# Two gated cross-attention and feed-forward layers with FP4 and INT8 quantisation

A Trainium2 kernel in raw Bass, and a series of changes to it. Each change is traced through the code, then its result is given.

The kernel runs in four parts: `prepare` loads and quantises the weights, `project` forms the projections, `attend` computes the first layer's softmax attention, and `feed` does the rest over 16 units of 256 tokens. Each part gives every engine that it uses its own instruction stream, and `attend` and `feed` are software pipelines in which step i works on unit i - d at stage d, with unrolled steps before and after a `Fori` loop. Tensors are double-buffered by parity `p` where stages overlap, while PSUM tensors such as `w_ps` are shared by several stages. A `Lane` is a semaphore that counts the instructions of one stage: `wait` asks for a mark inside a unit, and `before` asks that a number of whole units be finished.

## The inputs

The reference program's inputs, by name, type and shape:

~~~text
x: float32 [8, 512, 256]
ctx_1024: float32 [8, 512, 256]
g_xattn: float32 [2]
g_ffn: float32 [2]
L0_xattn_Wq: float32 [256, 256]
L0_xattn_bq: float32 [256]
L0_xattn_Wk: float32 [256, 256]
L0_xattn_bk: float32 [256]
L0_xattn_Wv: float32 [256, 256]
L0_xattn_bv: float32 [256]
L0_xattn_Wo: float32 [256, 256]
L0_xattn_bo: float32 [256]
L0_ffn_w_gate: float32 [704, 256]
L0_ffn_w_up: float32 [704, 256]
L0_ffn_w_down: float32 [256, 704]
L1_xattn_Wq: float32 [256, 256]
L1_xattn_bq: float32 [256]
L1_xattn_Wk: float32 [256, 256]
L1_xattn_bk: float32 [256]
L1_xattn_Wv: float32 [256, 256]
L1_xattn_bv: float32 [256]
L1_xattn_ln_gamma: float32 [256]
L1_xattn_ln_beta: float32 [256]
L1_ffn_weight: float32 [256, 256]
L1_ffn_bias: float32 [256]
~~~

## The kernel

This version passes the check below. Parts that the changes do not touch are left out, as marked.

~~~python
import numpy as np
from contextlib import ExitStack
import concourse.bass as bass
from concourse import mybir
F32 = mybir.dt.float32
F16 = mybir.dt.float16
BF16 = mybir.dt.bfloat16
U32 = mybir.dt.uint32
ALU = mybir.AluOpType
ACT = mybir.ActivationFunctionType
AX_X = mybir.AxisListType.X
P = 128
B, T, D = 8, 512, 256
H, DK = 16, 16
F = 704
KEEP = int(T * 0.9)
DROP = T - KEEP
TT = T // P
DC = D // P
FB = 16
FC = -(-F // P)
FL = F - (FC - 1) * P
NEG = -1.0e30
ROUND = 1.5 * 2.0 ** 23
LN_EPS = 1e-5
FIRST = 3
W_LIFT = 64.0
class Lane:
    def __init__(self, book, name, step=1):
        self.book, self.name, self.step = book, name, step
        self.sem = book.sem(name)
        self.per = book.plan.get(name, {}).get("", 1)
        self.open = None
    def begin(self, eng, u):
        self.eng, self.u, self.n, self.open = eng, u, 0, {}
        return self
    def do(self, ins):
        ins.then_inc(self.sem, self.step)
        self.n += 1
        return ins
    def last(self):
        self.eng.wait_ge(self.sem, (self.u * self.per + self.n) * self.step)
    def mark(self, name):
        self.open[name] = self.n
    def end(self):
        self.open[""] = self.n
        known = self.book.seen.setdefault(self.name, self.open)
        assert known == self.open, (self.name, known, self.open)
    def at(self, name, u):
        plan = self.book.plan.get(self.name, {})
        return (u * self.per + plan.get(name, 1)) * self.step
class Book:
    def __init__(self, nc, ctx, plan):
        self.nc, self.ctx, self.plan, self.seen, self.lanes = nc, ctx, plan, {}, {}
    def sem(self, name):
        return self.ctx.enter_context(self.nc.semaphore("s_" + name))
# ... lines 57 to 59 left out
    def wait(self, eng, where, u=0):
        name, _, mark = where.partition(".")
        if isinstance(u, int) and u < 0:
            return
        eng.wait_ge(self.lanes[name].sem, self.lanes[name].at(mark, u))
    def before(self, eng, name, u):
        ln = self.lanes[name]
        if not (isinstance(u, int) and u == 0):
            eng.wait_ge(ln.sem, u * ln.per * ln.step)
    def settle(self, eng):
        eng.nop(nofuse=True)
def fp4_grid(ln, e, src, tmp, small, lift=1.0):
    q, m, grid = tmp
    amax, inv, sc, s_hi, s_lo = small
    wide = inv.unsqueeze(2).to_broadcast([P, src.shape[1], FB])
    ln.do(e.tensor_reduce(amax, src, AX_X, ALU.max, apply_absolute_value=True))
    ln.last()
    ln.do(e.tensor_scalar(sc, amax, 1.0 / 6.0, 1e-12, ALU.mult, ALU.max))
    ln.last()
    ln.do(e.reciprocal(inv, sc))
    ln.do(e.tensor_scalar(s_hi.bitcast(U32), sc.bitcast(U32), 0xFFFFC000, None, ALU.bitwise_and))
    ln.last()
    ln.do(e.tensor_tensor(q, src, wide, ALU.mult))
    ln.do(e.tensor_tensor(s_lo, sc, s_hi, ALU.subtract))
    ln.last()
    ln.do(e.tensor_scalar(m.bitcast(U32), q.bitcast(U32), 0x7F800000, None, ALU.bitwise_and))
    if lift != 1.0:
        ln.do(e.tensor_scalar(s_hi, s_hi, lift, None, ALU.mult))
        ln.do(e.tensor_scalar(s_lo, s_lo, lift, None, ALU.mult))
    ln.last()
    ln.do(e.tensor_scalar(m, m, 1.0, ROUND / 2, ALU.max, ALU.mult))
    ln.last()
    ln.do(e.tensor_tensor(q, q, m, ALU.add))
    ln.last()
    ln.do(e.tensor_tensor(grid, q, m, ALU.subtract))
def fp4_parts(ln, e, grid, small, hi, lo):
    for part, s in ((hi, small[3]), (lo, small[4])):
        ln.do(e.tensor_tensor(part, grid, s.unsqueeze(2).to_broadcast([P, grid.shape[1], FB]), ALU.mult))
def blocks(x):
    return x.rearrange("p c (n d) -> p (c n) d", d=FB)
def build(nc, a, out, plan):
    nc.disable_value_cache = True
    ctx = ExitStack()
    with ctx:
        bk = Book(nc, ctx, plan)
        def sb(name, shape, dt, scope=ctx):
            return scope.enter_context(nc.sbuf_tensor(name, shape, dt))
        def dram(name, shape, dt):
            return nc.dram_tensor(name, shape, dt, kind="Internal").ap()
# ... lines 109 to 133 left out
def prepare(nc, bk, a, g):
    ident, ident16, wt, wq1, cols, rows, gate = (g[n] for n in "ident ident16 wt wq1 cols rows gate".split())
    wo = g["wo"]
    wgu, wdn, w8, bqw, blk = (g[n] for n in "wgu wdn w8 bqw blk".split())
    lane, wait = bk.lane, bk.wait
    with ExitStack() as sc:
        def sb(name, shape, dt):
            return sc.enter_context(nc.sbuf_tensor(name, shape, dt))
        wn = sb("wn", [P, 6, DC, D], F32)
        w8n = sb("w8n", [P, DC, D], F32)
        gn = sb("gn", [P, 2 * FC, D], F32)
        dn = sb("dn", [P, DC, F], F32)
        q = sb("fq", [P, 2 * FC * D], F32)
        m = sb("fm", [P, 2 * FC * D], F32)
        grid = sb("fg", [P, 2 * FC * D], BF16)
        s4 = [sb(f"fs{n}", [P, 2 * FC * D // FB], F32) for n in range(5)]
        ghl = sb("ghl", [P, 2, 2 * FC, D], F16)
        dhl = sb("dhl", [P, 2, DC, F], F16)
        ones = sb("ones_p", [P, P], F32)
        graw = sb("graw", [P, 4], F32)
        brow, brow2 = sb("brow", [1, 2, D], F32), sb("brow2", [1, 2, D], F32)
        m8 = sb("m8", [P, DC, 3], F32)
        w8q = sb("w8q", [P, DC, D], F32)
        diag = sb("diag", [P, DC, P], F32)
        bank = [sc.enter_context(nc.psum_tensor(f"pp{n}", [P, 512], F32)) for n in range(4)]
        bank16 = [sc.enter_context(nc.psum_tensor(f"pq{n}", [P, 1024], F16)) for n in range(4)]
        s_w = bk.sem("w")
        s_v = bk.sem("vec")
        s_q = bk.sem("qw")
        po, dv, ac, pe = lane("p0pool"), lane("p0dve"), lane("p0act"), lane("p0pe")
        po2 = lane("p0b")
# ... lines 165 to 169 left out
        def _(e):
            for n, name in enumerate(names):
                e.dma_start(wn[:, n], a[name].rearrange("(c p) i -> p c i", p=P)).then_inc(s_w, 16)
            e.dma_start(wq1[:, :, :], a["L1_xattn_Wq"].rearrange("(c p) i -> p c i", p=P)).then_inc(s_w, 16)
            e.dma_start(w8n[:, :, :], a["L1_ffn_weight"].rearrange("(c p) i -> p c i", p=P)).then_inc(s_w, 16)
            for n, name in enumerate(["L0_xattn_bq", "L0_xattn_bk"]):
                e.dma_start(brow[:, n], a[name].unsqueeze(0)).then_inc(s_v, 16)
            for n, name in enumerate(["L1_xattn_bq", "L1_xattn_bk"]):
                e.dma_start(cols[:, 2 + n], a[name].rearrange("(c p) -> p c", p=P),
                            allow_slow_non_contiguous=True).then_inc(s_v, 16)
            for n, name in enumerate(["L0_xattn_bv", "L1_xattn_bv", "L0_xattn_bo", "L1_xattn_ln_gamma",
                                      "L1_xattn_ln_beta"]):
                e.dma_start(rows[:, n], a[name].partition_broadcast(P)).then_inc(s_v, 16)
            e.dma_start(rows[:, 6], a["L1_ffn_bias"].partition_broadcast(P)).then_inc(s_v, 16)
            for n, name in enumerate(["g_xattn", "g_ffn"]):
                e.dma_start(graw[:, 2 * n:2 * n + 2], a[name].partition_broadcast(P)).then_inc(s_v, 16)
            wait(e, "p0pool.zero")
            for n, name in enumerate(["L0_ffn_w_gate", "L0_ffn_w_up"]):
                e.dma_start(gn[:, n * FC:n * FC + FC - 1],
                            a[name][0:(FC - 1) * P].rearrange("(c p) i -> p c i", p=P)).then_inc(s_q, 16)
                e.dma_start(gn[0:last, n * FC + FC - 1], a[name][(FC - 1) * P:F]).then_inc(s_q, 16)
            e.dma_start(dn[:, :, :], a["L0_ffn_w_down"].rearrange("(c p) i -> p c i", p=P)).then_inc(s_q, 16)
        @block.gpsimd
        def _(e):
            po.begin(e, 0)
            po.do(e.memset(gn[:, FC - 1], 0.0))
            po.do(e.memset(gn[:, 2 * FC - 1], 0.0))
            po.mark("zero")
            po.do(e.memset(ident[:, :], 0.0))
            po.do(e.memset(ident16[:, :], 0.0))
            po.do(e.memset(ones[:, :], 1.0))
            po.do(e.memset(blk[:, :], 0.25))
            po.last()
            for x in (ident, ident16):
                po.do(e.affine_select(out=x[:, :], in_=x[:, :], compare_op=ALU.not_equal, fill=1.0,
                                      base=0, pattern=[[-1, P]], channel_multiplier=1))
            bv = blk[:, :].rearrange("p (n d) -> p n d", d=DK)
            po.do(e.affine_select(out=bv, in_=bv, compare_op=ALU.is_ge, fill=0.0,
                                  base=0, pattern=[[-DK, P // DK], [0, DK]], channel_multiplier=1))
            po.last()
            po.do(e.affine_select(out=bv, in_=bv, compare_op=ALU.is_ge, fill=0.0,
                                  base=DK - 1, pattern=[[DK, P // DK], [0, DK]], channel_multiplier=-1))
            po.mark("const")
            po.end()
# ... lines 214 to 318 left out
        def _(e):
# ... lines 320 to 336 left out
            for c in range(DC):
                dv.do(e.tensor_scalar(w8q[:, c], w8n[:, c], m8[:, c, 2:3], ROUND, ALU.mult, ALU.add))
                dv.do(e.tensor_scalar(diag[:, c], ident[:, :], m8[:, c, 1:2], None, ALU.mult))
            dv.last()
            dv.do(e.tensor_scalar(w8q[:, :, :], w8q[:, :, :], ROUND, 127.0, ALU.subtract, ALU.min))
            dv.last()
            dv.do(e.tensor_scalar(w8q[:, :, :], w8q[:, :, :], -128.0, None, ALU.max))
            dv.mark("w8")
            for c in range(DC):
                dv.do(e.tensor_scalar(bqw[:, c], ones[:, :], cols[:, 2, c:c + 1], None, ALU.mult))
            wait(e, "p0act.gate")
            dv.do(e.tensor_scalar(rows[:, 2], rows[:, 2], gate[:, 0:1], None, ALU.mult))
            dv.do(e.tensor_scalar(rows[:, 3:5], rows[:, 3:5], gate[:, 1:2], None, ALU.mult))
            dv.do(e.tensor_scalar(rows[:, 6], rows[:, 6], gate[:, 3:4], None, ALU.mult))
            wait(e, "p0pe.w8")
            dv.do(e.tensor_copy(w8[:, :, :].rearrange("p c n -> p (c n)"), bank[2][:, :]))
            wait(e, "p0pe.ws")
            dv.do(e.tensor_scalar(rows[:, 5], bank[3][:, 0:D], gate[:, 3:4], None, ALU.mult))
            e.wait_ge(s_q, 16 * 5)
            dv.last()
            def quant(src, hi, lo):
                nb = src.shape[1]
                tmp = [x[:, 0:nb * FB].rearrange("p (n d) -> p n d", d=FB) for x in (q, m, grid)]
                small = [x[:, 0:nb] for x in s4]
                fp4_grid(dv, e, src, tmp, small, lift=W_LIFT)
                dv.last()
                fp4_parts(dv, e, tmp[2], small, hi, lo)
            quant(blocks(gn[:, :, :]), *[blocks(ghl[:, k]) for k in range(2)])
            dv.mark("fp4g")
            dv.last()
            quant(blocks(dn[:, :, :]), *[blocks(dhl[:, k]) for k in range(2)])
            dv.mark("fp4d")
            dv.end()
def layernorm_stats(ln, e, x, st, mv, ve):
    n = x.shape[1]
    for t in range(n):
        ln.do(e.bn_stats(st[:, t], x[:, t]))
    ln.last()
    ln.book.settle(e)
    for t in range(n):
        ln.do(e.bn_aggr(mv[:, t], st[:, t]))
    ln.last()
    ln.do(e.tensor_scalar(ve, mv[:, :, 1], LN_EPS, None, ALU.add))
def rsqrt_guess(ln, e, y, t, ve):
    ln.do(e.activation(t, ve, ACT.Ln))
# ... lines 382 to 392 left out
def project(nc, bk, a, g):
# ... lines 394 to 398 left out
    with ExitStack() as sc:
        def sb(name, shape, dt=F32, n=2):
            return [sc.enter_context(nc.sbuf_tensor(f"{name}{i}", shape, dt)) for i in range(n)]
        x_in, c_in = sb("x_in", [P, TT, D]), sb("c_in", [P, TT, D])
        st, mv = sb("st", [P, TT, 6]), sb("mv", [P, TT, 2])
        ve, rs, tmp = sb("ve", [P, TT]), sb("rs", [P, TT]), sb("tmp", [P, TT])
        tl = sb("tl", [P, TT])
        xn = sb("xn", [P, TT, D])
        xT, cT = sb("xT", [P, DC, T]), sb("cT", [P, DC, T])
        q_p, k_p = sb("q_p", [P, 2, DC, T], F16), sb("k_p", [P, 2, DC, T], F16)
        v_s, m_s = sb("v_s", [P, TT, D]), sb("m_s", [P, DC * D + D])
        gram, x1, rb = sb("gram", [P, DC, D]), sb("x1", [P, DC, D]), sb("rb", [P, D])
        c1, c1w = sb("c1", [P, DC]), sb("c1w", [P, DC, P])
        kvt, kvs = sb("kvt", [P, DC, P]), sb("kvs", [P, DC, P])
        ones = sc.enter_context(nc.sbuf_tensor("ones_c", [P, P], F32))
        psT = sc.enter_context(nc.psum_tensor("psT", [P, 4, 512], F32))
        psP = sc.enter_context(nc.psum_tensor("psP", [P, 4, 512], F32))
        s_one = bk.sem("one1")
        for p in range(2):
            lane(f"ld{p}", 16)
            lane(f"ln{p}")
            lane(f"rs{p}")
            lane(f"pe{p}")
            lane(f"dv{p}")
            lane(f"ac{p}")
            lane(f"st{p}", 16)
        L = bk.lanes
        block = sc.enter_context(nc.Block())
        def turns(e, body):
            body(0)
            with e.Fori(1, B // 2) as j:
                body(j)
        @block.sync
        def _(e):
            def load(j, p):
                ln = L[f"ld{p}"].begin(e, j)
                bk.before(e, f"ln{p}", j)
                bk.before(e, f"pe{p}", j)
                bk.settle(e)
                for dst, src in ((x_in[p], a["x"]), (c_in[p], a["ctx_1024"])):
                    ln.do(e.dma_start(dst[:, :, :], src[2 * j + p].rearrange("(c p) d -> p c d", p=P)))
                ln.end()
            def store(j, p):
                ln = L[f"st{p}"].begin(e, j)
                b = 2 * j + p
                wait(e, f"dv{p}.q", j)
                bk.settle(e)
                for w in range(3):
                    ln.do(e.dma_start(q_scr[b].rearrange("c w d h t -> w (d h) c t")[w], q_p[p][:, w // 2]))
                wait(e, f"dv{p}.k", j)
                bk.settle(e)
                for w in range(3):
                    ln.do(e.dma_start(k_scr[b].rearrange("c w d h t -> w (d h) c t")[w], k_p[p][:, w % 2]))
                wait(e, f"dv{p}.v", j)
                bk.settle(e)
                ln.do(e.dma_start(v_scr[b], v_s[p][:, :, :]))
                wait(e, f"dv{p}.m", j)
                wait(e, f"ac{p}.m", j)
                bk.settle(e)
                ln.do(e.dma_start(m_scr[b], m_s[p][:, :]))
                ln.end()
            bk.settle(e)
            for p in range(2):
                load(0, p)
            with e.Fori(0, B // 2 - 1) as j:
                for p in range(2):
                    store(j, p)
                    load(j + 1, p)
            for p in range(2):
                store(B // 2 - 1, p)
            for p in range(2):
                bk.before(e, f"st{p}", B // 2)
        @block.tensor
        def _(e):
            e.wait_ge(s_one, 1)
            def body(j):
                for p in range(2):
                    o, oj = 1 - p, j + p
                    ln = L[f"pe{p}"].begin(e, j)
                    wait(e, f"ln{p}.xn", j)
                    bk.before(e, f"ac{o}", oj)
                    for c in range(DC):
# ... lines 481 to 534 left out
                    ln.mark("x1")
                    wait(e, f"dv{p}.x1", j)
                    for jc in range(DC):
                        for ic in range(DC):
# ... lines 539 to 556 left out
        def _(e):
# ... lines 558 to 577 left out
            def take(j, p):
# ... lines 579 to 598 left out
                ln.mark("c1w")
                wait(e, f"pe{p}.x1", j)
                for c in range(DC):
                    ln.do(e.scalar_tensor_tensor(out=x1[p][:, c], in0=rows[:, BV1], scalar=c1[p][:, c:c + 1],
# ... lines 603 to 619 left out
                ln.end()
            def body(j):
                norm(j, 0)
                norm(j, 1)
                take(j, 0)
                take(j, 1)
            turns(e, body)
        @block.scalar
        def _(e):
            e.preload_act_table_set("natural_log_exp_and_others")
            def guess(j, p):
                ln = L[f"rs{p}"].begin(e, j)
                wait(e, f"ln{p}.var", j)
                rsqrt_guess(ln, e, rs[p][:, :], tl[p][:, :], ve[p][:, :])
                ln.end()
            def take(j, p):
                ln = L[f"ac{p}"].begin(e, j)
                bk.before(e, f"st{p}", j)
                wait(e, f"pe{p}.xT", j)
                ln.do(e.activation(xT[p][:, :, :], psT[:, 0:2], ACT.Copy))
                ln.mark("xT")
                for w, bank, dst, bias in (("q", 0, q_p, cols[:, 0]), ("k", 2, k_p, cols[:, 1])):
                    wait(e, f"pe{p}.{w}", j)
                    for c in range(DC):
                        ln.do(e.activation(dst[p][:, 0, c], psP[:, bank + c], ACT.Identity, bias=bias[:, c:c + 1]))
                    ln.mark(w)
                wait(e, f"pe{p}.gram", j)
                ln.do(e.activation(gram[p][:, :, :].rearrange("p c n -> p (c n)"), psP[:, 2], ACT.Copy))
                ln.mark("gram")
                wait(e, f"pe{p}.m", j)
                ln.do(e.activation(m_s[p][:, 0:DC * D], psP[:, 3], ACT.Copy))
                ln.mark("m")
                ln.end()
            def body(j):
                guess(j, 0)
                guess(j, 1)
                take(j, 0)
                take(j, 1)
            turns(e, body)
def attend(nc, bk, g):
# ... lines 660 to 662 left out
    HU = H // 2
    NP = HU // 2
    UNITS = 2 * B
    STEPS = HU * TT
    LEAD = 6
    KA, KB = 3 * DK, 3 * DK + 3
    with ExitStack() as sc:
        def sb(name, shape, dt=F32, n=2):
            return [sc.enter_context(nc.sbuf_tensor(f"{name}{i}", shape, dt)) for i in range(n)]
# ... lines 672 to 683 left out
        ps_a = sc.enter_context(nc.psum_tensor("ps_a", [P, 2, 512], F32))
        ps_b = sc.enter_context(nc.psum_tensor("ps_b", [P, 2, 512], F32))
        ps_v = sc.enter_context(nc.psum_tensor("ps_v", [P, 512], F32))
        ps_r = sc.enter_context(nc.psum_tensor("ps_r", [P, 1024], F16))
        ps_s = sc.enter_context(nc.psum_tensor("ps_s", [P, 512], F32))
        ps_m = sc.enter_context(nc.psum_tensor("ps_m", [P, 512], F32))
        s_set = bk.sem("set2")
        for p in range(2):
            lane(f"lx{p}", 16)
# ... lines 693 to 700 left out
        block = sc.enter_context(nc.Block())
        def col(s):
            h = s // TT
            n = h % 2 * NP + h // 2
            return slice(n, n + 1)
        class At:
            def __init__(self, j, k):
                self.j, self.p = j + k // 2, k % 2
        def turns(e, step):
            def at_of(i):
                return lambda d: At(0, i - d) if 0 <= i - d < UNITS else None
            for i in range(2 * FIRST):
                step(at_of(i))
            with e.Fori(FIRST, UNITS // 2 - 1) as j:
                for k in range(2):
                    step(lambda d, k=k: At(j, k - d))
            for i in range(UNITS - 2, UNITS + 4):
                step(at_of(i))
        def nxt(at):
            u = at(-1)
            return u
        @block.sync
        def _(e):
# ... lines 724 to 749 left out
            def leave(u):
# ... lines 751 to 754 left out
                ln.end()
            e.wait_ge(s_set, 3)
            load(At(0, 0), 0)
            def step(at):
                if at(0):
                    load(at(0), 1)
                if at(3):
                    leave(at(3))
                if at(1):
                    values(at(1))
                if at(-1):
                    load(at(-1), 0)
                if at(0):
                    place(at(0))
# ... lines 769 to 772 left out
        def _(e):
            for p in range(2):
                e.memset(k_st[p][:, :, :], 1.0).then_inc(s_set, 1)
            e.memset(vw[:, :, :], 0.0).then_inc(s_set, 1)
        @block.tensor
        def _(e):
# ... lines 779 to 867 left out
        def _(e):
            def step(at):
# ... lines 870 to 896 left out
                for s in range(STEPS):
# ... lines 898 to 904 left out
                    if s == STEPS // 2 and w:
                        assert not todo
                        weigh = L[f"vw{w.p}"].begin(e, w.j)
                        e.wait_ge(s_set, 3)
                        wait(e, f"pk{w.p}.mask", w.j)
                        wait(e, f"lv{w.p}.", w.j)
# ... lines 911 to 947 left out
        def _(e):
            e.preload_act_table_set("natural_log_exp_and_others")
            def step(at):
                a, b = at(0), at(1)
                if a:
                    ea = L[f"ea{a.p}"].begin(e, a.j)
                    bk.before(e, f"vr{a.p}", a.j)
                if b:
                    eb = L[f"eb{b.p}"].begin(e, b.j)
                for s in range(STEPS + LEAD):
                    if a and s < STEPS:
                        wait(e, f"va{a.p}.{s}", a.j)
                        if s >= 2:
                            wait(e, f"ea{a.p}.{s - 2}", a.j)
                        else:
                            bk.before(e, f"ea{1 - a.p}", a.j + a.p)
                        ea.do(e.activation(junk[s % 2][:, :], ps_a[:, s % 2], ACT.Exp,
                                           bias=nmax[a.p][:, s % TT, col(s)],
                                           accum_out=tot[a.p][:, s % TT, col(s)]))
                        ea.mark(str(s))
                    if a and s == STEPS:
                        er = L[f"er{a.p}"].begin(e, a.j)
                        ea.last()
                        er.do(e.activation(lnt[a.p][:, :, :], tot[a.p][:, :, :], ACT.Ln))
                        er.end()
                    n = s - LEAD
                    if b and 0 <= n:
                        h, t = n // TT, n % TT
                        if t == 0 and not (isinstance(b.j, int) and b.j == 0):
                            wait(e, f"p{'wx'[h >= HU // 2]}{b.p}.{h}", b.j - 1)
                        wait(e, f"pb{b.p}.{n}", b.j)
                        eb.do(e.activation(prob[b.p][:, h, t], ps_b[:, n % 2], ACT.Exp,
                                           accum_out=csum[b.p][:, t, h:h + 1]))
                        eb.mark(str(n))
                if a:
                    ea.end()
                if b:
                    eb.end()
            turns(e, step)
def feed(nc, bk, a, out, g):
    ident, ident16, wo, rows, gate, wgu, wdn, w8 = (g[n] for n in "ident ident16 wo rows gate wgu wdn w8".split())
    c_scr, m_scr = g["c_scr"], g["m_scr"]
    BO, GAM, BET, WS8, B8 = 2, 3, 4, 5, 6
    lane, wait, L = bk.lane, bk.wait, bk.lanes
    N = 2
    U = N * P
    UNITS = B * T // U
    LAST = 4
    GB, HB = N * D // FB, N * F // FB
    with ExitStack() as sc:
        def sb(name, shape, dt=F32, n=2):
            return [sc.enter_context(nc.sbuf_tensor(f"{name}{i}", shape, dt)) for i in range(n)]
        res = sb("res", [P, UNITS, N, D], n=1)[0]
        x_in, att = sb("x3_in", [P, N, D]), sb("att3", [P, DC, U])
        mat = sb("mat", [P, DC * D + D])
        xb = sb("xb", [P, N, D])
        st = [sb(f"st3{k}", [P, N, 6]) for k in range(4)]
        mv = [sb(f"mv3{k}", [P, N, 2]) for k in range(4)]
        ve, rs, tm = ([sb(f"{x}{k}", [P, N]) for k in range(4)] for x in ("ve3", "rs3", "tm3"))
        half = sb("half", [P, N], n=1)[0]
        gcol = sb("gcol", [P, 1], n=1)[0]
        xn, xq, xm = (sb(x, [P, N, D], n=1)[0] for x in ("xn3", "xq3", "xm3"))
        xg = sb("xg3", [P, N, D], BF16)
        xs = [sb(f"xs3{k}", [P, GB]) for k in range(5)]
        xh = sb("xh3", [P, 2, N, D], F16)
        xT = sb("xT3", [P, 2, DC, U], F16)
        sil, hid = sb("sil", [P, N, F]), sb("hid", [P, N, F], n=1)[0]
        hq, hm = sb("hq", [P, N, F], n=1)[0], sb("hm", [P, N, F], n=1)[0]
        hg = sb("hg", [P, N, F], BF16)
        hs = [sb(f"hs{k}", [P, HB]) for k in range(5)]
        hh = sb("hh", [P, 2, N, F], F16)
        hT = sb("hT", [P, FC, 2, U], F16)
        dec, decT, db = sb("dec", [P, N, D]), sb("decT", [P, DC, U]), sb("db", [P, N, D])
        y, n4, o_a = (sb(x, [P, N, D], n=1)[0] for x in ("y3", "n43", "o_a"))
        z, zg, rb, r4, ob, o_b = (sb(x, [P, N, D]) for x in ("z3", "zg3", "rb3", "r43", "ob3", "o_b"))
        am8, sc8, iv8 = (sb(x, [P, N]) for x in ("am8", "sc8", "iv8"))
        q8, q8T = sb("q8", [P, N, D], F16), sb("q8T", [P, DC, U], F16)
        gu = sc.enter_context(nc.psum_tensor("gu", [P, 4, 512], F32))
        tr16 = sc.enter_context(nc.psum_tensor("tr16", [P, 1024], F16))
        tr32 = sc.enter_context(nc.psum_tensor("tr32", [P, 512], F32))
        w_ps = sc.enter_context(nc.psum_tensor("w_ps", [P, 512], F32))
        o_ps = sc.enter_context(nc.psum_tensor("o_ps", [P, 512], F32))
        s_half, s_col = bk.sem("half"), bk.sem("col")
        HALF_F = F // 2
        for p in range(2):
            for n in ("ldx", "ldm", "sto"):
                lane(f"{n}{p}", 16)
            for n in ("t0", "t1", "t2", "t3", "t4",
                      "t4q", "t3d", "t1x",
                      "a1x", "a1s", "a2h", "a3", "a4",
                      "v0", "v1", "v2", "v3", "v4",
                      "g0", "g1", "g2", "g3"):
                lane(f"{n}{p}")
        block = sc.enter_context(nc.Block())
        class At:
            def __init__(self, j, k):
                self.j, self.p, self.n = j + k // 2, k % 2, 2 * j + k
                self.oj = self.j + self.p
        def turns(e, step):
            def at_of(i):
                return lambda d: At(0, i - d) if 0 <= i - d < UNITS else None
            for i in range(2 * FIRST):
                step(at_of(i))
            with e.Fori(FIRST, UNITS // 2 - 1) as j:
                for k in range(2):
                    step(lambda d, k=k: At(j, k - d))
            for i in range(UNITS - 2, UNITS + LAST):
                step(at_of(i))
        @block.sync
        def _(e):
            def load(u):
                p, j = u.p, u.j
                ln = L[f"ldx{p}"].begin(e, j)
                bk.before(e, f"g0{p}", j)
                bk.settle(e)
                bk.before(e, f"t0{p}", j)
                bk.settle(e)
                ln.do(e.dma_start(x_in[p][:, :, :], a["x"][j, p * U:p * U + U].rearrange("(c p) d -> p c d", p=P)))
                for c in range(DC):
                    ln.do(e.dma_start(att[p][:, c], c_scr[c, j][:, p * U:p * U + U]))
                ln.end()
            def step(at):
                if at(4):
                    u = at(4)
                    s = L[f"sto{u.p}"].begin(e, u.j)
                    wait(e, f"v4{u.p}.", u.j)
                    bk.settle(e)
                    s.do(e.dma_start(out[u.j, u.p * U:u.p * U + U].rearrange("(c p) d -> p c d", p=P),
                                     o_b[u.p][:, :, :]))
                    s.end()
                if at(2):
                    u = at(2)
                    m = L[f"ldm{u.p}"].begin(e, u.j)
                    bk.before(e, f"t3{u.p}", u.j)
                    bk.before(e, f"g3{u.p}", u.j)
                    bk.settle(e)
                    m.do(e.dma_start(mat[u.p][:, :], m_scr[u.j]))
                    m.end()
                if at(-1):
                    load(at(-1))
            load(At(0, 0))
            turns(e, step)
            for p in range(2):
                bk.before(e, f"sto{p}", UNITS // 2)
        @block.gpsimd
        def _(e):
            e.memset(half[:, :], -0.5).then_inc(s_half, 1)
            e.wait_ge(s_half, 1)
            def rsqrt(ln, k, p):
                ln.do(e.tensor_tensor(rs[k][p][:, :], ve[k][p][:, :], half[:, :], ALU.pow))
            def step(at):
                if at(0):
                    u = at(0)
                    p, j = u.p, u.j
                    ln = L[f"g0{p}"].begin(e, j)
                    wait(e, f"ldx{p}.", j)
                    bk.before(e, f"v0{p}", j)
                    ln.do(e.tensor_tensor(xb[p][:, :, :], x_in[p][:, :, :],
                                          rows[:, BO].unsqueeze(1).to_broadcast([P, N, D]), ALU.add))
                    ln.mark("xb")
                    wait(e, f"v0{p}.var", j)
                    rsqrt(ln, 0, p)
                    ln.mark("rs")
                    wait(e, f"v0{p}.grid", j)
                    bk.before(e, f"t1x{p}", j)
                    fp4_parts(ln, e, blocks(xg[p][:, :, :]), [x[p][:, :] for x in xs],
                              *[blocks(xh[p][:, k]) for k in range(2)])
                    ln.end()
                if at(3):
# ... lines 1117 to 1142 left out
                if at(1):
# ... lines 1144 to 1147 left out
                    bk.before(e, f"t2{p}", j)
                    fp4_parts(ln, e, blocks(hg[p][:, :, :]), [x[p][:, :] for x in hs],
                              *[blocks(hh[p][:, k]) for k in range(2)])
                    ln.end()
                if at(2):
# ... lines 1153 to 1159 left out
        def _(e):
            def products(dst, pairs):
                for n, (l, r) in enumerate(pairs):
                    ins = e.matmul(dst, l, r, start=(n == 0), stop=(n == len(pairs) - 1))
                return ins
            def step(at):
                if at(0):
                    u = at(0)
                    p, j = u.p, u.j
                    ln = L[f"t0{p}"].begin(e, j)
                    wait(e, f"ldx{p}.", j)
                    if at(3):
                        wait(e, f"v2{at(3).p}.x2", at(3).j)
                    elif at(1):
                        wait(e, f"v0{at(1).p}.x1", at(1).j)
                    for t in range(N):
                        ins = products(w_ps[:, t * D:t * D + D],
                                       [(att[p][:, c, t * P:t * P + P], wo[:, c]) for c in range(DC)])
                    ln.do(ins)
                    ln.end()
                if at(4):
                    u = at(4)
                    p, j = u.p, u.j
                    ln = L[f"t4q{p}"].begin(e, j)
# ... lines 1184 to 1260 left out
                if at(2):
# ... lines 1262 to 1283 left out
                    if at(0):
                        wait(e, f"v0{at(0).p}.x1", at(0).j)
                    for t in range(N):
                        pairs = []
# ... lines 1288 to 1297 left out
        def _(e):
            def step(at):
                if at(4):
                    u = at(4)
                    ln = L[f"a4{u.p}"].begin(e, u.j)
                    wait(e, f"t4q{u.p}.", u.j)
                    bk.before(e, f"t4{u.p}", u.j)
                    ln.do(e.activation(q8T[u.p][:, :, :].rearrange("p c t -> p (c t)"), tr16[:, 0:DC * U], ACT.Copy))
                    ln.end()
                if at(3):
                    u = at(3)
                    ln = L[f"a3{u.p}"].begin(e, u.j)
                    wait(e, f"t3d{u.p}.", u.j)
                    bk.before(e, f"t3{u.p}", u.j)
                    ln.do(e.activation(decT[u.p][:, :, :].rearrange("p c t -> p (c t)"), tr32[:, :], ACT.Copy))
                    ln.end()
                if at(1):
                    u = at(1)
                    p, j = u.p, u.j
                    ln = L[f"a1x{p}"].begin(e, j)
                    wait(e, f"t1x{p}.", j)
                    bk.before(e, f"t1{p}", j)
                    ln.do(e.activation(xT[p][:, :, :, :].rearrange("p k c t -> p (k c t)"), tr16[:, :], ACT.Copy))
                    ln.end()
                    ln = L[f"a1s{p}"].begin(e, j)
                    bk.before(e, f"v1{p}", j)
                    for t in range(N):
                        wait(e, f"t1{p}.0{t}", j)
                        ln.do(e.activation(sil[p][:, t].rearrange("p (a b) -> p a b", a=2), gu[:, 0:2, 0:HALF_F],
                                           ACT.Silu, scale=1.0 / W_LIFT))
                        ln.mark(str(t))
                    ln.end()
                if at(2):
                    u = at(2)
                    p, j = u.p, u.j
                    ln = L[f"a2h{p}"].begin(e, j)
                    bk.before(e, f"t2{p}", j)
                    for r in range(FC // 2):
                        wait(e, f"t2{p}.T{r}", j)
                        full = 2 if r < FC // 2 - 1 else 1
                        ln.do(e.activation(hT[p][:, 2 * r:2 * r + full].rearrange("p c k t -> p (c k t)"),
                                           tr16[:, 0:full * 2 * U], ACT.Copy))
                        if full == 1:
                            ln.do(e.activation(hT[p][0:FL, FC - 1].rearrange("p k t -> p (k t)"),
                                               tr16[0:FL, 2 * U:4 * U], ACT.Copy))
                        ln.mark(str(r))
                    ln.end()
            turns(e, step)
        @block.vector
        def _(e):
            e.tensor_scalar(gcol[:, :], gate[:, 2:3], 1.0 / W_LIFT, None, ALU.mult).then_inc(s_col, 1)
            def stats(ln, x, k, p, mark):
                layernorm_stats(ln, e, x, st[k][p], mv[k][p], ve[k][p][:, :])
                ln.mark(mark)
            def normal(ln, dst, x, k, p, guess, j):
                wait(e, guess, j)
                ln.last()
                newton(ln, e, rs[k][p][:, :], ve[k][p][:, :], tm[k][p][:, :])
                for t in range(N):
                    ln.do(e.tensor_scalar(dst[:, t], x[:, t], mv[k][p][:, t, 0:1], rs[k][p][:, t:t + 1],
                                          ALU.subtract, ALU.mult))
            def step(at):
                if at(4):
# ... lines 1361 to 1371 left out
                    ln.last()
                    ln.do(e.tensor_tensor(o_b[p][:, :, :], o_a[:, :, :], ob[p][:, :, :], ALU.add))
                    ln.end()
                if at(0):
                    u = at(0)
                    p, j = u.p, u.j
                    ln = L[f"v0{p}"].begin(e, j)
                    bk.before(e, f"v0{1 - p}", u.oj)
                    wait(e, f"t0{p}.", j)
                    wait(e, f"g0{p}.xb", j)
                    r = res[:, u.n]
                    ln.do(e.tensor_tensor(r, w_ps[:, :].rearrange("p (n d) -> p n d", n=N), xb[p][:, :, :], ALU.add))
                    ln.mark("x1")
                    ln.last()
                    stats(ln, r, 0, p, "var")
                    normal(ln, xn, r, 0, p, f"g0{p}.rs", j)
                    ln.last()
                    fp4_grid(ln, e, blocks(xn[:, :, :]), [blocks(x[:, :, :]) for x in (xq, xm, xg[p])],
                             [x[p][:, :] for x in xs])
                    ln.mark("grid")
                    ln.end()
                if at(3):
                    u = at(3)
                    p, j = u.p, u.j
                    ln = L[f"v3{p}"].begin(e, j)
                    bk.before(e, f"v3{1 - p}", u.oj)
                    wait(e, f"t3{p}.", j)
                    wait(e, f"g3{p}.db", j)
                    ln.do(e.tensor_tensor(y[:, :, :], o_ps[:, :].rearrange("p (n d) -> p n d", n=N),
                                          db[p][:, :, :], ALU.add))
                    ln.mark("y")
                    ln.last()
# ... lines 1404 to 1406 left out
                    wait(e, f"g3{p}.zg", j)
                    ln.do(e.tensor_tensor(r4[p][:, :, :], zg[p][:, :, :], rb[p][:, :, :], ALU.add))
                    ln.last()
                    stats(ln, r4[p], 3, p, "var2")
                    normal(ln, n4, r4[p], 3, p, f"g3{p}.rs3", j)
                    ln.last()
                    ln.do(e.tensor_reduce(am8[p][:, :], n4[:, :, :], AX_X, ALU.max, apply_absolute_value=True))
                    ln.last()
                    ln.do(e.tensor_scalar(sc8[p][:, :], am8[p][:, :], 1e-8, 1.0 / 127.0, ALU.max, ALU.mult))
# ... lines 1416 to 1420 left out
                    ln.last()
                    ln.do(e.tensor_scalar(n4[:, :, :], n4[:, :, :], ROUND, 127.0, ALU.subtract, ALU.min))
                    ln.last()
                    bk.before(e, f"t4q{p}", j)
                    ln.do(e.tensor_scalar(q8[p][:, :, :], n4[:, :, :], -128.0, None, ALU.max))
                    ln.mark("q8")
                    ln.end()
                if at(1):
# ... lines 1429 to 1432 left out
                    for t in range(N):
                        wait(e, f"t1{p}.1{t}", j)
                        wait(e, f"a1s{p}.{t}", j)
                        ln.do(e.scalar_tensor_tensor(out=hid[:, t].rearrange("p (a b) -> p a b", a=2),
                                                     in0=gu[:, 2:4, 0:HALF_F], scalar=1.0 / W_LIFT,
                                                     in1=sil[p][:, t].rearrange("p (a b) -> p a b", a=2),
                                                     op0=ALU.mult, op1=ALU.mult))
                        ln.mark(f"h{t}")
                    ln.last()
                    bk.before(e, f"g1{p}", j)
                    fp4_grid(ln, e, blocks(hid[:, :, :]),
                             [blocks(x[:, :, :]) for x in (hq, hm, hg[p])],
                             [x[p][:, :] for x in hs])
                    ln.end()
                if at(2):
                    u = at(2)
                    p, j = u.p, u.j
                    ln = L[f"v2{p}"].begin(e, j)
                    wait(e, f"t2{p}.down", j)
                    r = res[:, u.n]
                    bk.settle(e)
                    e.wait_ge(s_col, 1)
                    ln.do(e.scalar_tensor_tensor(out=r, in0=w_ps[:, :].rearrange("p (n d) -> p n d", n=N),
                                                 scalar=gcol[:, :], in1=r, op0=ALU.mult, op1=ALU.add))
                    ln.mark("x2")
                    ln.last()
                    stats(ln, r, 1, p, "var")
                    normal(ln, dec[p], r, 1, p, f"g2{p}.", j)
                    ln.mark("dec")
                    ln.end()
            turns(e, step)
_OUTS = [((B, T, D), "float32")]
def make(nc, inputs, plan):
    arrays, a = {}, {}
    for name, x in inputs.items():
        x = np.ascontiguousarray(x)
        arrays[f"in_{name}"] = x
        a[name] = nc.dram_tensor(f"in_{name}", x.shape, mybir.dt.from_np(x.dtype), kind="ExternalInput").ap()
    out = nc.dram_tensor("out_0", [B, T, D], F32, kind="ExternalOutput").ap()
    return arrays, build(nc, a, out, plan)
def kernel(**inputs):
    import concourse.bacc as bacc
    from concourse.bass_utils import run_bass_kernel_spmd
    plan = make(bacc.Bacc("TRN2", target_bir_lowering=False, num_devices=1), inputs, {})[1]
# ... lines 1477 to 1482 left out
~~~

## The check

Each version is built for the chip and then run in the instruction-level simulator with its race detector on. The run must end, and the outputs must be finite and agree with the reference within bounds. A version can fail by a data race (a PSUM bank conflict among them), a semaphore race, a deadlock, NaN or inf, wrong values, a read of memory that it has not written, or a refusal by the build. The simulator fills memory that was never written with NaN and refuses most reads of bytes that still belong to an earlier tile.

## Change 1, to the kernel above

~~~diff
--- before.py
+++ after.py
@@ -69,7 +69,7 @@
     def settle(self, eng):
         eng.nop(nofuse=True)
 def fp4_grid(ln, e, src, tmp, small, lift=1.0):
-    q, m, grid = tmp
+    q, m, near, grid = tmp
     amax, inv, sc, s_hi, s_lo = small
     wide = inv.unsqueeze(2).to_broadcast([P, src.shape[1], FB])
     ln.do(e.tensor_reduce(amax, src, AX_X, ALU.max, apply_absolute_value=True))
@@ -87,11 +87,11 @@
         ln.do(e.tensor_scalar(s_hi, s_hi, lift, None, ALU.mult))
         ln.do(e.tensor_scalar(s_lo, s_lo, lift, None, ALU.mult))
     ln.last()
-    ln.do(e.tensor_scalar(m, m, 1.0, ROUND / 2, ALU.max, ALU.mult))
+    ln.do(e.tensor_scalar(grid, m, 1.0, 96.0, ALU.max, ALU.mult))
     ln.last()
-    ln.do(e.tensor_tensor(q, q, m, ALU.add))
+    ln.do(e.tensor_tensor(near, q, grid, ALU.add))
     ln.last()
-    ln.do(e.tensor_tensor(grid, q, m, ALU.subtract))
+    ln.do(e.tensor_tensor(grid, near, grid, ALU.subtract))
 def fp4_parts(ln, e, grid, small, hi, lo):
     for part, s in ((hi, small[3]), (lo, small[4])):
         ln.do(e.tensor_tensor(part, grid, s.unsqueeze(2).to_broadcast([P, grid.shape[1], FB]), ALU.mult))
@@ -145,7 +145,7 @@
         dn = sb("dn", [P, DC, F], F32)
         q = sb("fq", [P, 2 * FC * D], F32)
         m = sb("fm", [P, 2 * FC * D], F32)
-        grid = sb("fg", [P, 2 * FC * D], BF16)
+        near, grid = sb("fv", [P, 2 * FC * D], BF16), sb("fg", [P, 2 * FC * D], BF16)
         s4 = [sb(f"fs{n}", [P, 2 * FC * D // FB], F32) for n in range(5)]
         ghl = sb("ghl", [P, 2, 2 * FC, D], F16)
         dhl = sb("dhl", [P, 2, DC, F], F16)
@@ -356,11 +356,11 @@
             dv.last()
             def quant(src, hi, lo):
                 nb = src.shape[1]
-                tmp = [x[:, 0:nb * FB].rearrange("p (n d) -> p n d", d=FB) for x in (q, m, grid)]
+                tmp = [x[:, 0:nb * FB].rearrange("p (n d) -> p n d", d=FB) for x in (q, m, near, grid)]
                 small = [x[:, 0:nb] for x in s4]
                 fp4_grid(dv, e, src, tmp, small, lift=W_LIFT)
                 dv.last()
-                fp4_parts(dv, e, tmp[2], small, hi, lo)
+                fp4_parts(dv, e, tmp[3], small, hi, lo)
             quant(blocks(gn[:, :, :]), *[blocks(ghl[:, k]) for k in range(2)])
             dv.mark("fp4g")
             dv.last()
@@ -425,8 +425,7 @@
         L = bk.lanes
         block = sc.enter_context(nc.Block())
         def turns(e, body):
-            body(0)
-            with e.Fori(1, B // 2) as j:
+            with e.Fori(0, B // 2) as j:
                 body(j)
         @block.sync
         def _(e):
@@ -709,9 +708,9 @@
         def turns(e, step):
             def at_of(i):
                 return lambda d: At(0, i - d) if 0 <= i - d < UNITS else None
-            for i in range(2 * FIRST):
+            for i in range(4):
                 step(at_of(i))
-            with e.Fori(FIRST, UNITS // 2 - 1) as j:
+            with e.Fori(2, UNITS // 2 - 1) as j:
                 for k in range(2):
                     step(lambda d, k=k: At(j, k - d))
             for i in range(UNITS - 2, UNITS + 4):
@@ -1007,13 +1006,13 @@
         half = sb("half", [P, N], n=1)[0]
         gcol = sb("gcol", [P, 1], n=1)[0]
         xn, xq, xm = (sb(x, [P, N, D], n=1)[0] for x in ("xn3", "xq3", "xm3"))
-        xg = sb("xg3", [P, N, D], BF16)
+        xv, xg = sb("xv3", [P, N, D], BF16, n=1)[0], sb("xg3", [P, N, D], BF16)
         xs = [sb(f"xs3{k}", [P, GB]) for k in range(5)]
         xh = sb("xh3", [P, 2, N, D], F16)
         xT = sb("xT3", [P, 2, DC, U], F16)
         sil, hid = sb("sil", [P, N, F]), sb("hid", [P, N, F], n=1)[0]
         hq, hm = sb("hq", [P, N, F], n=1)[0], sb("hm", [P, N, F], n=1)[0]
-        hg = sb("hg", [P, N, F], BF16)
+        hv, hg = sb("hv", [P, N, F], BF16, n=1)[0], sb("hg", [P, N, F], BF16)
         hs = [sb(f"hs{k}", [P, HB]) for k in range(5)]
         hh = sb("hh", [P, 2, N, F], F16)
         hT = sb("hT", [P, FC, 2, U], F16)
@@ -1046,9 +1045,9 @@
         def turns(e, step):
             def at_of(i):
                 return lambda d: At(0, i - d) if 0 <= i - d < UNITS else None
-            for i in range(2 * FIRST):
+            for i in range(LAST):
                 step(at_of(i))
-            with e.Fori(FIRST, UNITS // 2 - 1) as j:
+            with e.Fori(LAST // 2, UNITS // 2 - 1) as j:
                 for k in range(2):
                     step(lambda d, k=k: At(j, k - d))
             for i in range(UNITS - 2, UNITS + LAST):
@@ -1386,7 +1385,7 @@
                     stats(ln, r, 0, p, "var")
                     normal(ln, xn, r, 0, p, f"g0{p}.rs", j)
                     ln.last()
-                    fp4_grid(ln, e, blocks(xn[:, :, :]), [blocks(x[:, :, :]) for x in (xq, xm, xg[p])],
+                    fp4_grid(ln, e, blocks(xn[:, :, :]), [blocks(x[:, :, :]) for x in (xq, xm, xv, xg[p])],
                              [x[p][:, :] for x in xs])
                     ln.mark("grid")
                     ln.end()
@@ -1441,7 +1440,7 @@
                     ln.last()
                     bk.before(e, f"g1{p}", j)
                     fp4_grid(ln, e, blocks(hid[:, :, :]),
-                             [blocks(x[:, :, :]) for x in (hq, hm, hg[p])],
+                             [blocks(x[:, :, :]) for x in (hq, hm, hv, hg[p])],
                              [x[p][:, :] for x in hs])
                     ln.end()
                 if at(2):
~~~

The change reworks `fp4_grid` to round through a new BF16 buffer `near` with the multiplier 96.0, and starts the loops of `project`, `attend` and `feed` earlier. Two things are to be checked: whether the BF16 writes of `near` and `grid` round `q` to the same grid values as before, and whether every wait inside the three loops is right at its new first `j`.

The mask `0x7F800000` leaves in `m` the power of two of `q`, and `sc` is `amax` over 6, so after the max `m` counts as 1, 2 or 4. `grid` then holds 96, 192 or 384, each exact in BF16. With |`q`| up to 2, 4 and 6, `near` stays in [64, 128), [128, 256) or [256, 512), where BF16 values stand 0.5, 1 and 2 apart. `ROUND / 2` gave the same steps in fp32, and 96 is an even number of steps, as `ROUND / 2` is, so ties match. A `q` within 2^-18 times `m` of a midpoint can take the other neighbour, which is as near to within 2^-17 times `m`. The subtraction is exact. Vector alone touches `near`, and in `feed` its waits on `g0` and `g1` stand ahead of the first write of `grid`.

In `project`, `before` at 0 becomes a wait for 0, which is met at once. In `attend` and `feed`, `At(j, k - d)` at `j` = 2, `k` = 0 names unit 4 - d. The drains end at step `UNITS` + 3, so no stage is deeper than 4 and no unit is below 0. The wait at `b.j - 1` has unit 3 as `b` and asks for index 0. Every wait printed in these two loops names a real unit.

Verdict: it passes the check.

Result: the version passed the check.

## Change 2, to the kernel above

~~~diff
--- before.py
+++ after.py
@@ -1046,9 +1046,9 @@
         def turns(e, step):
             def at_of(i):
                 return lambda d: At(0, i - d) if 0 <= i - d < UNITS else None
-            for i in range(2 * FIRST):
+            for i in range(LAST):
                 step(at_of(i))
-            with e.Fori(FIRST, UNITS // 2 - 1) as j:
+            with e.Fori(LAST // 2, UNITS // 2 - 1) as j:
                 for k in range(2):
                     step(lambda d, k=k: At(j, k - d))
             for i in range(UNITS - 2, UNITS + LAST):
@@ -1170,8 +1170,6 @@
                     wait(e, f"ldx{p}.", j)
                     if at(3):
                         wait(e, f"v2{at(3).p}.x2", at(3).j)
-                    elif at(1):
-                        wait(e, f"v0{at(1).p}.x1", at(1).j)
                     for t in range(N):
                         ins = products(w_ps[:, t * D:t * D + D],
                                        [(att[p][:, c, t * P:t * P + P], wo[:, c]) for c in range(DC)])
~~~

The change starts the `feed` loop at `LAST // 2` after `LAST` unrolled steps, and removes the `elif at(1)` wait ahead of the `t0{p}` matmuls. Two things are to be checked: whether each `t0{p}` write of `w_ps` in the unrolled steps follows the `v0` read of the preceding unit, and whether the waits in the loop body hold when `j` begins at `LAST // 2`.

`w_ps` holds 512 fp32 columns, one whole 2 KiB bank. In step 0 the tensor engine writes it for unit 0 and `ln.do(ins)` raises `t00` to 1. Vector reads it in `v0` only after `wait(e, f"t0{p}.", j)` and `wait(e, f"g0{p}.xb", j)`. In step 1 `at(3)` is None, so unit 1's products stand behind `wait(e, f"ldx{p}.", j)` alone, and sync issued that load in step 0 with both `before` calls at 0, which wait for nothing. No line ahead of them makes the tensor engine wait for `v0{p}.x1` of unit 0. Its second write of `w_ps` can therefore run before or during vector's read. The Trainium skill's PSUM page says that the hardware does not arbitrate such an access to one bank.

In the loop `at(3)` always exists: at `j` = 2 it is unit 1, and the wait for its `x2` stands, which vector issues in step 3 after the `v0` of unit 3. The loop is sound; the unrolled steps race on `w_ps`.

Verdict: it fails with a data race.

Result: the version failed with a data race.

~~~text
PsumBankConflict: PSUM bank conflict (core 0): DVE READ(w_ps) and the earlier PE WRITE(w_ps) both use PSUM bank 6, partitions 0-31, and nothing orders them: the earlier instruction is PE instruction #2354 and engine DVE is only synchronized with PE instructions through #2350. Two engines may not access one 2048-byte PSUM bank within the same 32-partition quadrant at the same time, reads included and whether or not their bytes overlap (here partitions 0-127 on PE and 0-127 on DVE): the bank is one single-ported RAM per partition and the hardware does not arbitrate. On trn2 the NEFF runs to completion and NRT reports TRAINIUM_NC_ERROR_TYPE_PSUM_COLLISION (NRT_EXEC_COMPLETED_WITH_ERR, code 1004), a colliding read can return corrupted data and a colliding Activation or DVE write is mostly dropped; measured for every pairing of a PE write, an Activation read or write and a DVE read or write in one block, clean across quadrants and across banks. Order the two with a semaphore wait, or put them on different banks. (neuron-cc's scheduler fences such pairs, in a pass concourse does not run; Tile serializes the accesses to each PSUM bank.)
[cut]
~~~

## Change 3, on top of change 1

This one passes the check and is taken as given; later changes start from it.

~~~diff
--- before.py
+++ after.py
@@ -23,7 +23,6 @@
 NEG = -1.0e30
 ROUND = 1.5 * 2.0 ** 23
 LN_EPS = 1e-5
-FIRST = 3
 W_LIFT = 64.0
 class Lane:
     def __init__(self, book, name, step=1):
~~~

## Change 4, on top of change 3

~~~diff
--- before.py
+++ after.py
@@ -359,7 +359,7 @@
                 small = [x[:, 0:nb] for x in s4]
                 fp4_grid(dv, e, src, tmp, small, lift=W_LIFT)
                 dv.last()
-                fp4_parts(dv, e, tmp[3], small, hi, lo)
+                fp4_parts(dv, e, tmp[2], small, hi, lo)
             quant(blocks(gn[:, :, :]), *[blocks(ghl[:, k]) for k in range(2)])
             dv.mark("fp4g")
             dv.last()
@@ -424,7 +424,8 @@
         L = bk.lanes
         block = sc.enter_context(nc.Block())
         def turns(e, body):
-            with e.Fori(0, B // 2) as j:
+            body(0)
+            with e.Fori(1, B // 2) as j:
                 body(j)
         @block.sync
         def _(e):
~~~

The change passes `tmp[2]` instead of `tmp[3]` to `fp4_parts` in `quant`, and runs `body(0)` ahead of a loop from 1 in the `turns` of `project`. Two things are to be checked: whether `tmp[2]` holds the grid values that `ghl` and `dhl` are to be built from, and whether the peeled `body(0)` records the same lane counts and marks as the loop body.

`tmp` is built from `(q, m, near, grid)`, and `fp4_grid` unpacks it in that order, so `tmp[2]` is `near`. There `near` is `q` plus the 96, 192 or 384 that `grid` holds at that moment; the offset leaves only in the last line, which writes `near` minus `grid` into `grid`, that is `tmp[3]`. `fp4_parts` multiplies what it is given by `s_hi` and `s_lo`. A weight with `q` = 0 must give 0 and now gives 96 times its scale. Every element lies between 94 and 390 where -6 to 6 belongs, and the sign is lost too. `dv.last()` stands ahead of the call, so the read is ordered; the operand is simply the wrong one. `ghl` and `dhl` carry the gate, up and down weights.

`body(0)` followed by `Fori(1, 4)` gives each lane four units, as the loop from 0 did. `begin` sets `n` to 0 for each unit, and only `do` raises it, so a `before` that issues no wait at 0 alters no count or mark. The peel holds; the feed-forward weights are wrong.

Verdict: it gives wrong values.

Result: the version gave wrong values.

~~~text
output 0 (8, 512, 256): relative error 8.726e+04 (under 2e-2 is asked for); farthest at (5, 326, 181): -902066.0625 for 0.28462445735931396
~~~
